# A change to a kernel

A Trainium2 kernel in raw Bass. Each change is traced through the code before it is run; then its result is given, and at the end why.

## The inputs

The reference program's inputs, by name, type and shape:

~~~text
x: float32 [4, 512, 128]
ctx_1024: float32 [4, 32, 128]
L0_attn_gate_w: float32 [128, 1, 7]
L0_attn_gate_b: float32 [128]
L0_attn_cand_w: float32 [128, 1, 7]
L0_attn_cand_b: float32 [128]
L0_attn_log_decay: float32 [128]
L0_attn_out_w: float32 [128, 128]
L0_attn_out_b: float32 [128]
L0_attn_norm_w: float32 [128]
L0_xattn_ln1_g: float32 [128]
L0_xattn_ln1_b: float32 [128]
L0_xattn_ln2_g: float32 [128]
L0_xattn_ln2_b: float32 [128]
L0_xattn_Wq: float32 [128, 1024]
L0_xattn_Wkv: float32 [128, 2048]
L0_xattn_Wo: float32 [1024, 128]
L0_ffn_Wq: float32 [128, 128]
L0_ffn_bq: float32 [128]
L0_ffn_Wk: float32 [128, 128]
L0_ffn_bk: float32 [128]
L0_ffn_Wv: float32 [128, 128]
L0_ffn_bv: float32 [128]
L0_ffn_Wo: float32 [128, 128]
L0_ffn_bo: float32 [128]
L0_ffn_router_w: float32 [128, 1]
L0_ffn_router_b: float32 [1]
L0_ffn_W1: float32 [4, 128, 512]
L0_ffn_b1: float32 [4, 512]
L0_ffn_W2: float32 [4, 512, 128]
L0_ffn_b2: float32 [4, 128]
L0_ffn_ln1_g: float32 [128]
L0_ffn_ln1_b: float32 [128]
L0_ffn_ln2_g: float32 [128]
L0_ffn_ln2_b: float32 [128]
L1_attn_norm1_w: float32 [128]
L1_attn_norm2_w: float32 [128]
L1_attn_conv_w: float32 [128, 4]
L1_attn_conv_b: float32 [128]
L1_attn_wq: float32 [128, 128]
L1_attn_wk: float32 [128, 128]
L1_attn_wv: float32 [128, 128]
L1_attn_wb: float32 [128, 16]
L1_attn_wa: float32 [128, 16]
L1_attn_wo: float32 [128, 128]
L1_attn_wg: float32 [128, 345]
L1_attn_wu: float32 [128, 345]
L1_attn_wd: float32 [345, 128]
L1_xattn_Wq: float32 [128, 128]
L1_xattn_bq: float32 [128]
L1_xattn_Wk: float32 [128, 128]
L1_xattn_bk: float32 [128]
L1_xattn_Wv: float32 [128, 128]
L1_xattn_bv: float32 [128]
L1_xattn_Wo: float32 [128, 128]
L1_xattn_bo: float32 [128]
L1_ffn_ln1_w: float32 [128]
L1_ffn_ln2_w: float32 [128]
L1_ffn_wqkv: float32 [192, 128]
L1_ffn_wo: float32 [128, 128]
L1_ffn_gate_w: float32 [8, 128]
L1_ffn_w13: float32 [8, 512, 128]
L1_ffn_w2: float32 [8, 128, 256]
~~~

## The kernel

This version passes the check below. Parts that the changes do not touch are left out, as marked.

~~~python
from contextlib import ExitStack
import numpy as np
import concourse.bass as bass
from concourse import mybir
ALU = mybir.AluOpType
ACT = mybir.ActivationFunctionType
AX = mybir.AxisListType
F32 = mybir.dt.float32
I32 = mybir.dt.int32
BF16 = mybir.dt.bfloat16
B, T, D = 4, 512, 128
H, HD = 16, 8
XH, XD = 16, 64
S = 32
KEYS = T + S
# ... lines 16 to 25 left out
CB = 16
# ... lines 27 to 29 left out
OUT_LAG = 8
NEG = -1.0e30
# ... lines 32 to 57 left out
def program(nc, xT, ctxT, vecs, groups, out, stages=6):
    ctx = ExitStack()
    with ctx:
# ... lines 61 to 63 left out
        def sem(name):
            if name not in sem_of:
                sem_of[name] = ctx.enter_context(nc.semaphore(name))
            return sem_of[name]
        vec = sb("vec", NVEC)
        x_cur = sb("x_cur", B * T).rearrange("p (b t) -> p b t", b=B)
        x_aux = sb("x_aux", B * T).rearrange("p (b t) -> p b t", b=B)
        cent = sb("cent", B * T).rearrange("p (b t) -> p b t", b=B)
        dev = sb("dev", B * T).rearrange("p (b t) -> p b t", b=B)
# ... lines 73 to 77 left out
        reg2 = sb("reg2", max(width["wM0"], width["wM1"]))
# ... lines 79 to 82 left out
        wt = {}
# ... lines 84 to 90 left out
        arena = sb("arena", arena_cols)
        ps = ctx.enter_context(nc.psum_tensor("ps", [128, 8, 512], F32))
        def v(name, i=0, n=1):
            c = VEC[name][0] + i
            return vec[:, c:c + n]
        class Carve:
            def __init__(self):
                self.at = 0
            def __call__(self, cols):
                a = arena[:, self.at:self.at + cols]
                self.at += cols
                assert self.at <= arena_cols, self.at
                return a
        ident, ones = wt["ident"], wt["ones"]
        class Norm:
            count = 0
            def __init__(self, chunks, ready, gain=None, bias=None, eps="eps5", mean=True, other_table=False,
                         plus=None, act_squares=(0,)):
# ... lines 109 to 113 left out
            def tmp(self, buf, n):
                _, _, w, slot = self.chunks[n]
                return buf[:, slot, 0:w]
            def centred(self, n):
                src, _, w, slot = self.chunks[n]
                return src if not self.mean else ps[:, slot, 0:w] if n in self.on_act else self.tmp(cent, n)
            def pe_centre(self, e, n):
                src, _, w, slot = self.chunks[n]
# ... lines 122 to 124 left out
                e.matmul(ps[:, slot, 0:w], wt["centre"], src, start=True, stop=True).then_inc(sem("norm_mean"), 1)
# ... lines 126 to 128 left out
                return sem("norm_sq"), self.first_sq + n + 1 - sum(a < n for a in self.on_act)
            def pe_var(self, e, n):
                _, _, w, slot = self.chunks[n]
# ... lines 132 to 134 left out
                e.matmul(ps[:, 4 + slot, 0:w], ones, self.tmp(dev, n), start=True, stop=True).then_inc(sem("norm_var"), 1)
            def act_square(self, e, n):
                e.wait_ge(sem("norm_mean"), self.first_mean + n + 1)
                if self.before:
                    e.wait_ge(sem("norm_done"), self.before)
                e.activation(self.tmp(dev, n), self.centred(n), ACT.Square).then_inc(sem("norm_sq_act"), 1)
            def act_root(self, e, n):
                _, _, w, slot = self.chunks[n]
                e.wait_ge(sem("norm_var"), self.first + n + 1)
                e.activation(self.tmp(dev, n), ps[:, 4 + slot, 0:w], ACT.Ln, bias=v(self.eps)).then_inc(sem("norm_ln"), 1)
                e.wait_ge(sem("norm_ln"), self.first + n + 1)
                e.activation(self.tmp(dev, n), self.tmp(dev, n), ACT.Exp, scale=-0.5).then_inc(sem("norm_dev"), 1)
            def dve_square(self, e, n):
                c = self.centred(n)
# ... lines 149 to 156 stand in the diff
                    e.wait_ge(sem("norm_done"), self.before)
                e.tensor_tensor(self.tmp(dev, n), c, c, ALU.mult).then_inc(sem("norm_sq"), 1)
            def dve_scale(self, e, n):
                dst, c = self.chunks[n][1], self.centred(n)
                e.wait_ge(sem("norm_dev"), self.first + n + 1)
                if self.gain is None:
                    e.tensor_tensor(dst, c, self.tmp(dev, n), ALU.mult).then_inc(sem("norm_done"), 1)
                elif self.bias is None:
                    last = dst if self.plus is None else self.tmp(cent, n)
# ... lines 166 to 179 stand in the diff
                        o = e.scalar_tensor_tensor(out=dst, in0=self.tmp(cent, n), scalar=v(self.bias),
                                                   in1=self.plus[:, n, :], op0=ALU.add, op1=ALU.add)
# ... lines 182 to 198 stand in the diff
                N = len(items)
                for t in range(N + 2):
                    if t == B and t < N:
# ... lines 202 to 228 left out
        def add_norms(*norms):
            items = [(n, b) for n in norms for b in range(len(n.chunks))]
            for n in norms[1:]:
                n.before = norms[0].first
            pe_steps.append(norm_pe(items))
            act_steps.append(norm_act(items))
            dve_steps.append(norm_dve(items))
        def batches(src, dst):
            return [(src[:, b, :], dst[:, b, :], T, b) for b in range(B)]
# ... lines 238 to 240 left out
        final = None
        link_count = [0]
        def link(e, ins):
            link_count[0] += 1
            ins.then_inc(sem("dve_link"), 1)
            e.wait_ge(sem("dve_link"), link_count[0])
# ... lines 247 to 249 left out
        P = TAPS // 2
# ... lines 251 to 267 left out
        n_ctx = make_norm([(ctx_in[:, :], ctx_ln[:, :], B * S, 3)], [(sem("load_ctx"), 16)], gain="x_ln1_g",
                          bias="x_ln1_b", other_table=True)
        def b1_dve(e):
# ... lines 271 to 275 left out
            for n, (acc, w, b0) in enumerate(((cand, "cand_w", 0), (gate, "gate_w", PB))):
                for k in range(TAPS):
                    src = x_pad[:, b0:, k:k + T]
# ... lines 279 to 316 left out
        def b1_pe(e):
# ... lines 318 to 326 left out
                i.then_inc(sem("b1_gate"), 1)
            norm_pe([(n_ctx, 0)])(e)
# ... lines 329 to 335 stand in the diff
        act_steps.append(b1_act)
        dve_steps.append(b1_dve)
        n1 = make_norm(batches(y1, x_aux), counted("b1_y"), gain="norm_w", eps="eps_attn", mean=False, plus=x_cur)
        n2 = make_norm(batches(x_aux, x_cur), [n1.done(b) for b in range(B)], act_squares=(0, 2))
        n_lat = make_norm(batches(x_cur, x_aux), [n2.done(b) for b in range(B)], gain="x_ln2_g", bias="x_ln2_b")
        add_norms(n1, n2, n_lat)
        if stages >= 2:
            b1_done = n2.done(B - 1)
            Wq, Wkv, Wo = wt["Wq"], wt["Wkv"], wt["Wo"]
            XP, XPAIRS, XHALF = B * 8, B * 32, KEYS // 2
# ... lines 346 to 353 left out
            x_vc = c(B * XH * XD).rearrange("p (b n) -> p b n", b=B)
# ... lines 355 to 366 left out
            def v_at(i):
                b, hp, r = i // 32, i // 4 % 8, i % 4
                if b + 1 < B and hp >= 2 and r == 1:
                    return b + 1, hp - 2
# ... lines 371 to 376 stand in the diff
            for i in range(XPAIRS + 7):
                r, n = i % 4, i // 4 + 1
                if r == 1:
                    if out_at(i) is not None:
# ... lines 381 to 386 stand in the diff
                        uses7.append(("k", n))
# ... lines 388 to 400 stand in the diff
                    if at7[use] > 1:
                        e.wait_ge(sem("bank7_read"), at7[use] - 1)
                def proj(what, n):
                    b, hp = divmod(n, 8)
                    e.wait_ge(*n_lat.done(b))
# ... lines 406 to 411 stand in the diff
                             start=True, stop=True).then_inc(sem("v_proj"), 1)
                def scores(P):
# ... lines 414 to 416 left out
                    e.wait_ge(sem("bank7_read"), at7["k", n])
                    e.wait_ge(sem("ctx_keys"), n + 1)
# ... lines 419 to 455 left out
                        i.then_inc(sem("pv_done"), 1)
# ... lines 457 to 487 left out
                for i in range(XPAIRS + 7):
# ... lines 489 to 494 left out
                    if r == 2:
                        if out_at(i - 1) is not None:
                            out(out_at(i - 1), 1)
                        elif n < XP:
                            proj("q", n)
                    if r == 3:
# ... lines 501 to 506 stand in the diff
                        transposes(i - 2)
                    if r == 3 and 0 <= (i - 7) // 4 < XP:
                        pv((i - 7) // 4, (0, 1))
                    if r == 0 and 0 <= (i - 8) // 4 < XP:
                        pv((i - 8) // 4, (2, 3))
                    if r == 1:
                        if out_at(i) is not None:
                            out(out_at(i), 0)
# ... lines 515 to 522 stand in the diff
                    e.wait_ge(sem("v_proj"), count + 1)
                    if b >= 2:
                        e.wait_ge(sem("pv_done"), 8 * (b - 1))
                    return e.copy(x_vv[:, b % 2, k, a * 512:a * 512 + 512], ps[:, bank, :])
                def exp(P, r):
# ... lines 528 to 530 left out
                    at_ = 2 * P % 4 + r
                    e.activation(prob_of(P, r).rearrange("p (a k) -> p a k", a=2), score_banks(r), ACT.Exp,
                                 bias=x_neg[:, at_:at_ + 1], accum_out=x_sums[:, at_:at_ + 1]).then_inc(sem("exp_done"), 1)
# ... lines 534 to 537 left out
                        e.wait_ge(sem("pv_done"), n - 1)
# ... lines 539 to 544 left out
                for m in range(2 * B):
                    b, a = divmod(m, 2)
                    e.wait_ge(sem("ctx_k_proj"), 9 + m)
                    e.copy(x_vc[0:2 * S, b, a * 512:a * 512 + 512], ps[0:2 * S, m % 4, :]).then_inc(sem("ctx_k_read"), 1)
                for j in range(8):
                    v_copy(0, j, 4 + j % 2, j).then_inc(sem("v_read"), 1)
                for i in range(XPAIRS + 2):
# ... lines 552 to 557 stand in the diff
                    if i >= 2:
                        evacuate(i - 2, 0)
                        evacuate(i - 2, 1)
            def b2_dve(e):
# ... lines 562 to 569 left out
                def normalise(P):
                    at_ = 2 * P % 4
# ... lines 572 to 577 left out
                    e.wait_ge(sem("bank7_written"), qk_before["q", n] + 1)
                    if n >= 2:
                        e.wait_ge(sem("scored"), (n - 1) * 8)
                    e.tensor_scalar(x_qq[:, n % 2, :], ps[:, 7, :], 0.125, None, ALU.mult).then_inc(sem("bank7_read"), 1)
                def k_read(n):
                    e.wait_ge(sem("bank7_written"), qk_before["k", n] + 1)
                    for r in range(2):
                        i = e.tensor_copy(x_kt[64 * r:64 * r + 64, n % 2, MAIN[r]:MAIN[r] + T], ps[64 * r:64 * r + 64, 7, :])
                    i.then_inc(sem("bank7_read"), 1)
                def pv_read(g):
                    e.wait_ge(sem("pv_done"), g + 1)
                    if g >= 8 and g % 8 == 0:
                        e.wait_ge(sem("b2_out"), g // 8)
                    e.tensor_copy(ot_of(g % 8), ps[:, 7, :]).then_inc(sem("bank7_read"), 1)
                def ctx_read(g):
                    e.wait_ge(sem("ctx_turned"), 4 * g + 4)
                    if g >= 2:
                        e.wait_ge(sem("pv_done"), g - 1)
                    e.tensor_copy(x_ptc[0:2 * S, g % 2, :], ps[0:2 * S, 6, :]).then_inc(sem("ctx_probs"), 1)
# ... lines 597 to 602 stand in the diff
                    r, n = i % 4, i // 4 + 1
                    if r == 3 and n < XP:
                        (q_read if late(i) else k_read)(n)
                    if i < XPAIRS:
                        neg_max(i, 0)
# ... lines 608 to 613 stand in the diff
                        elif n < XP:
# ... lines 615 to 621 left out
            def b2_pool(e):
                e.wait_ge(*b1_done)
                for n in range(XP):
# ... lines 625 to 628 left out
                    for r in range(2):
                        at_ = T * (1 - r)
# ... lines 631 to 644 stand in the diff
            S1, S2 = 3, 2
            ROWS = 9 * HD
# ... lines 647 to 664 stand in the diff
            rs = stat[:, 0:16]
            ot = cent[:, 0, :]
            scr = nc.dram_tensor(tag + "_parts", (B, 2, 5 * HD, H * T), BF16, kind="Internal").ap()
            (score, max_done, score2, exp_done, m_split, m_rows, part_done, written, b7_read, split_q, split_k,
             parts_out) = (
                sem(f"{tag}_{x}") for x in ("score", "max", "score2", "exp", "m_split", "m_rows", "part", "written",
                                            "b7_read", "split_q", "split_k", "parts_out"))
# ... lines 672 to 684 stand in the diff
                if G % 4 == 0 and G // 4 + 1 < B and u % 3 == 0 and 3 <= u < 3 + 3 * NQ:
                    uses.append(("qk", G // 4 + 1, u // 3 - 1))
                if G % 4 == 0 and G // 4 < B and u == 15:
                    uses.append(("v", G // 4, 0))
# ... lines 689 to 692 left out
            at7 = {u: n_ + 1 for n_, u in enumerate(uses)}
            def keys(u):
                return (u % 4 + 1) * 128 if causal else T
            def pe(e):
                e.wait_ge(sem("load_" + load), 16)
                mats = [wt[w] for w in ([wq, rope[0], wk, rope[1]] if rope else [wq, wk])]
                def qk(b, j):
                    if b:
                        e.wait_ge(*src_ready[b])
                        e.wait_ge(b7_read, at7["qk", b, j] - 1)
                    else:
                        e.wait_ge(*src_ready[j])
                    e.matmul(ps[:, 7 if b else 4 + j, :], mats[j], src[:, b, :], start=True,
                             stop=True).then_inc(written, 1)
                def pv(n_):
# ... lines 708 to 710 left out
                    if p == 0:
                        e.wait_ge(b7_read, at7["v", b, 0])
                        if G:
                            e.wait_ge(raw_turned, groups_0 + G)
                    q0 = p * 128 if causal else 0
                    for j in range(4):
                        i = e.matmul(ps[32 * j:32 * j + 32, 5, q0:T], vv[:, b % 2, p, G % 4 * 4 + j, :],
                                     p_t[:, n_ % 2 * 4 + j, q0:T], start=(p == 0), stop=(p == 3),
                                     skip_group_check=True)
                    i.then_inc(part_done, 1)
                def out(b):
# ... lines 722 to 759 stand in the diff
                                         start=False, stop=True, skip_group_check=True)
# ... lines 761 to 775 left out
                    if G % 4 == 0 and G // 4 < B and u == 15:
                        b = G // 4
                        e.wait_ge(b7_read, at7["v", b, 0] - 1)
# ... lines 779 to 781 left out
                        i.then_inc(written, 1)
                    g, r = raw_group(step)
                    if r == 5 and g >= 0 and g % 4 == 3 and g < NG - 1:
# ... lines 785 to 795 stand in the diff
                            e.wait_ge(m_rows, 16 * (G - 2))
                        e.copy(m_sb[:, (G - 1) % 2, :], ps[0:12, 6, :]).then_inc(m_copied, 1)
                    if u == 8 and 1 <= G <= NG:
# ... lines 799 to 805 stand in the diff
                        e.wait_ge(score2, m + 1)
                        if m >= 8:
                            e.wait_ge(part_done, (m - 8) // 4 + 1)
                        q0 = u // 4 * 128 if causal else 0
                        e.activation(p_t[:, m % 8, q0:T], ps[:, S1 + m % S2, q0:T], ACT.Exp).then_inc(exp_done, 1)
            def split(e, b, which):
# ... lines 812 to 820 stand in the diff
                        else:
                            e.wait_ge(s_, base + step)
                            if step == 1:
                                i = e.tensor_tensor(rest, x, part[:, 0, :], ALU.subtract)
                            elif step == 2:
                                i = e.tensor_copy(part[:, 1, :], rest)
                            else:
                                i = e.tensor_tensor(part[:, 2, :], rest, part[:, 1, :], ALU.subtract)
                        i.then_inc(s_, 1)
            def dve(e):
                def qk(b, j):
                    e.wait_ge(written, at7["qk", b, j])
                    if b and j == 0:
                        e.wait_ge(split_q, 4 * b)
                        e.wait_ge(split_k, 4 * b)
                    bank = ps[:, 7 if b else 4 + j, :]
                    if rope:
                        e.scalar_tensor_tensor(out=dev[:, j, :], in0=bank, scalar=SC if j < 2 else 1.0,
                                               in1=wt["sin" if j % 2 else "cos"], op0=ALU.mult,
                                               op1=ALU.mult).then_inc(b7_read, 1)
                        if j % 2:
                            e.wait_ge(b7_read, at7["qk", b, j])
                            e.tensor_tensor(dev[:, j - 1, :], dev[:, j - 1, :], dev[:, j, :],
                                            ALU.add).then_inc(qk_ready, 1)
                    else:
                        if j == 0:
                            i = e.tensor_scalar(dev[:, 0, :], bank, v("f_bq"), SC, ALU.add, ALU.mult)
                        else:
                            i = e.tensor_scalar(dev[:, 2, :], bank, v("f_bk"), None, ALU.add)
                        i.then_inc(b7_read, 1)
                        e.wait_ge(b7_read, at7["qk", b, j])
                        e.nop().then_inc(qk_ready, 1)
                def total(b):
                    e.wait_ge(written, at7["out", b, 0])
# ... lines 855 to 859 left out
                    o.then_inc(b7_read, 1)
                def turn_back(b):
                    e.wait_ge(comb_done, groups_0 + 4 * (b + 1))
# ... lines 863 to 873 stand in the diff
                            e.wait_ge(m_split, 4 * (G - 1))
                        e.tensor_reduce(nm[:, G % 2, u // 4, u % 4:u % 4 + 1], ps[:, step % S1, 0:keys(u)], AX.X,
# ... lines 876 to 895 left out
                    if G % 4 == 1 and G // 4 < B and u == 0:
# ... lines 897 to 903 left out
                        if bias_v:
                            bias = wt[bias_v].rearrange("p (h d) -> p h d", h=H).unsqueeze(1).to_broadcast(
# ... lines 906 to 911 left out
            def pool(e):
# ... lines 913 to 931 left out
                def combine(g):
                    e.wait_ge(rs_done, groups_0 + g + 1)
                    if g % 4 == 0 and g:
                        e.wait_ge(ot_done, batches_0 + g // 4)
                    e.tensor_tensor(comb[:, :, 8 * (g % 4):8 * (g % 4) + 8], turned[:, g % 2, :, 0:HD],
                                    rs.unsqueeze(2).to_broadcast([128, 16, HD]), ALU.mult).then_inc(comb_done, 1)
                for G in range(NG + 3):
# ... lines 939 to 942 left out
                    if G % 4 < 2 and G // 4 + 1 < B:
                        split(e, G // 4 + 1, (G % 4,))
            def pack(e, b, w, hg):
# ... lines 946 to 952 stand in the diff
                    for i, ready in ((0, 1), (1, 3), (2, 4)):
                        for w in range(2):
# ... lines 955 to 974 stand in the diff
            pool_steps.append(pool)
# ... lines 976 to 983 stand in the diff
            mask = c(2 * 4 * T).rearrange("p (a e t) -> p a e t", a=2, e=4)
# ... lines 985 to 988 left out
            NI = E0 * C0
            def moe_pe(e):
                e.wait_ge(sem("load_wM0"), 16)
                def route(b):
                    e.wait_ge(*n3.done(b))
                    if b == 0:
                        e.wait_ge(*n3.done(3))
# ... lines 996 to 1018 left out
            def moe_act(e):
                for n in range(B * NI):
# ... lines 1021 to 1023 left out
                    e.activation(act_r[:, n % 4, :], ps[:, n % 4, :], ACT.Relu,
                                 bias=v("f_b1", n % NI)).then_inc(sem("relu_done"), 1)
# ... lines 1026 to 1066 left out
                        link(e, e.tensor_copy(wt_bf[:, 128:256], wt["causal"]))
# ... lines 1068 to 1084 left out
        def gated(tag, per, rows, src, src_done, w_gate, w_up, w_down, act_r, weight=None, load=None, weight_ready=None,
                  extra=None):
# ... lines 1087 to 1152 left out
        if stages >= 4:
# ... lines 1154 to 1167 left out
            M = B * NB
# ... lines 1169 to 1531 left out
        if stages >= 5:
# ... lines 1533 to 1607 left out
            def b5_dve(e):
# ... lines 1609 to 1619 left out
                def heads(b):
# ... lines 1621 to 1625 left out
                def total(b):
                    e.wait_ge(sem("b5_out"), b + 1)
                    e.scalar_tensor_tensor(out=x_aux[:, b, :], in0=ps[:, 6 + b % 2, :], scalar=v("c_bo"),
                                           in1=x_cur[:, b, :], op0=ALU.add, op1=ALU.add).then_inc(sem("b5_sum"), 1)
                hs = lambda x: x.unsqueeze(2).to_broadcast([128, H, S])
                for n_ in range(N5 + 8):
                    if n_ < N5:
# ... lines 1633 to 1638 left out
                        e.tensor_tensor(pc[:, a, :, :], score, hs(st5[:, 0, a, :]),
                                        ALU.subtract).then_inc(sem("b5_shift"), 1)
                    if 1 <= n_ <= N5:
                        m, a = n_ - 1, (n_ - 1) % 4
                        e.wait_ge(sem("b5_exp"), B + m + 1)
                        link(e, e.tensor_reduce(st5[:, 1, a, :], pc[:, a, :, :], AX.X, ALU.add))
                        e.reciprocal(st5[:, 2, a, :], st5[:, 1, a, :]).then_inc(sem("b5_recip"), 1)
                    if n_ >= 9 and (n_ - 9) % 4 == 0:
                        heads((n_ - 9) // 4)
                    if n_ >= 11 and (n_ - 11) % 4 == 0:
                        total((n_ - 11) // 4)
            def b5_pool(e):
                for n_ in range(N5):
                    a = n_ % 4
                    e.wait_ge(sem("b5_recip"), n_ + 1)
                    e.tensor_tensor(pc[:, a, :, :], pc[:, a, :, :],
                                    st5[:, 2, a, :].unsqueeze(2).to_broadcast([128, H, S]),
                                    ALU.mult).then_inc(sem("b5_prob"), 1)
            pool_steps.append(b5_pool)
            pe_steps.append(b5_pe)
# ... lines 1659 to 1661 left out
            final = n
        if stages >= 6:
            n6 = make_norm(batches(x_cur, x_aux), [final.done(b) for b in range(B)], gain="m_ln1_w", mean=False)
            add_norms(n, n6)
            b6_res = narrow(1, x_aux, [n6.done(b) for b in range(B)], x_aux, "b6", "wF", "m_q", "m_k", "m_v", "m_wo",
                            rope=("m_qr", "m_kr"))
# ... lines 1668 to 1840 left out
    parts = w.shape[:axis] + (H, HD) + w.shape[axis + 1:]
# ... lines 1842 to 1844 left out
    one = lambda a: np.asarray(a).reshape(-1, 1)
# ... lines 1846 to 1866 left out
    for n, (_, w) in VEC.items():
# ... lines 1868 to 1894 left out
    causal = np.where(np.arange(128)[None, :] > np.arange(128)[:, None], f(NEG), f(0))
# ... lines 1896 to 1937 left out
~~~

## The check

Each version is built for the chip and then run in the instruction-level simulator with its race detector on. The run must end, and the outputs must be finite and agree with the reference within bounds. A version can fail by a data race, a semaphore race, a deadlock, NaN or inf, wrong values, a read of memory that it has not written, or a refusal by the build. The simulator fills memory that was never written with NaN and refuses most reads of bytes that still belong to an earlier tile. The race detector takes semaphore waits and drains, with what follows from them, as order. Queue order serves between TensorE's matmuls and transposes, except in the row-tile case below; on another engine it does not order a compute instruction's write after an earlier compute instruction's read, whatever the distance. It also counts as data races, when nothing orders them, two engines on one PSUM bank and 32-partition quadrant, reads included; two matmuls from different row tiles of one tiling mode into one bank and quadrant; and two Pool instructions in which different Q7 cores both read or both write the same 16 partitions, the cores being counted from each operand's start partition. A wait on an engine's compute instruction covers its earlier compute instructions. Most reads of SBUF or PSUM bytes last written under another tensor's name are refused, padding included.

## Change 1, to the kernel above

~~~diff
--- before.py
+++ after.py
@@ -149,8 +149,7 @@
                 _, _, w, slot = self.chunks[n]
                 if self.mean:
                     e.wait_ge(sem("norm_mean"), self.first_mean + n + 1)
-                    e.tensor_copy(c, ps[:, slot, 0:w]).then_inc(sem("norm_cent"), 1)
-                    e.wait_ge(sem("norm_cent"), self.first_cent + n + 1 - sum(a < n for a in self.on_act))
+                    link(e, e.tensor_copy(c, ps[:, slot, 0:w]))
                 else:
                     e.wait_ge(*self.ready[n])
                 if self.before:
@@ -166,14 +165,12 @@
                     o = e.scalar_tensor_tensor(out=last, in0=c, scalar=v(self.gain), in1=self.tmp(dev, n), op0=ALU.mult,
                                                op1=ALU.mult)
                     if self.plus is not None:
-                        o.then_inc(sem("norm_scaled"), 1)
-                        e.wait_ge(sem("norm_scaled"), self.scaled + n + 1)
+                        link(e, o)
                         o = e.tensor_tensor(dst, self.tmp(cent, n), self.plus[:, n, :], ALU.add)
                     o.then_inc(sem("norm_done"), 1)
                 else:
-                    e.scalar_tensor_tensor(out=self.tmp(cent, n), in0=c, scalar=v(self.gain), in1=self.tmp(dev, n),
-                                           op0=ALU.mult, op1=ALU.mult).then_inc(sem("norm_scaled"), 1)
-                    e.wait_ge(sem("norm_scaled"), self.scaled + n + 1)
+                    link(e, e.scalar_tensor_tensor(out=self.tmp(cent, n), in0=c, scalar=v(self.gain),
+                                                   in1=self.tmp(dev, n), op0=ALU.mult, op1=ALU.mult))
                     if self.plus is None:
                         o = e.tensor_scalar(dst, self.tmp(cent, n), v(self.bias), None, ALU.add)
                     else:
@@ -182,17 +179,15 @@
                     o.then_inc(sem("norm_done"), 1)
             def done(self, n):
                 return sem("norm_done"), self.first + n + 1
-        counts = {x: 0 for x in ("mean", "scaled", "act", "sq", "cent")}
+        counts = {x: 0 for x in ("mean", "act", "sq")}
         def make_norm(*a, **k):
             n = Norm(*a, **k)
             N, A = len(n.chunks), len(n.on_act)
-            n.first_mean, n.scaled, n.before = counts["mean"], counts["scaled"], n.first
-            n.first_act, n.first_sq, n.first_cent = counts["act"], counts["sq"], counts["cent"]
+            n.first_mean, n.before = counts["mean"], n.first
+            n.first_act, n.first_sq = counts["act"], counts["sq"]
             counts["mean"] += N if n.mean else 0
-            counts["cent"] += N - A if n.mean else 0
             counts["act"] += A
             counts["sq"] += N - A
-            counts["scaled"] += N if n.bias is not None or n.plus is not None else 0
             return n
         def norm_pe(items):
             def f(e):
@@ -329,7 +324,7 @@
             for b in range(B):
                 e.wait_ge(sem("b1_scan"), b + 1)
                 if b == B - 1:
-                    e.wait_ge(sem("norm_cent"), 1)
+                    e.wait_ge(sem("norm_sq"), 1)
                 e.matmul(ps[:, b, :], wt["out_w"], hid[:, b, :], start=True, stop=True).then_inc(sem("b1_proj"), 1)
         pool_steps.append(b1_pool)
         pe_steps.append(b1_pe)
@@ -371,6 +366,13 @@
                 if b + 1 < B and hp in (4, 5) and r == 3:
                     return b + 1, hp + 2
                 return None
+            EARLY = dict(zip(((2, 1), (3, 1), (4, 1), (4, 3), (5, 1), (6, 1), (6, 3), (7, 1)),
+                             (("m", 0), ("s", 0), ("fq", 0), ("fk", 0), ("m", 1), ("s", 1), ("m", 2), ("s", 2))))
+            f_scr = reg2[:, 2048 + 2048:6144].rearrange("p (s t) -> p s t", s=4)
+            f_cent, f_dev = x_vc[:, 2, 0:T], x_vc[:, 2, T:2 * T]
+            f_normed, f_squared, f_rooted = sem("f_normed"), sem("f_squared"), sem("f_rooted")
+            def early_at(i):
+                return EARLY.get((i // 4 % 8, i % 4)) if i // 32 == B - 1 else None
             def late(i):
                 return out_at(i - i % 4 + 1) is not None
             uses7 = [("q", 0), ("k", 0)]
@@ -381,6 +383,8 @@
                         uses7.append(("out", out_at(i)))
                     elif v_at(i):
                         uses7.append(("v",) + v_at(i))
+                    elif early_at(i):
+                        uses7.append(early_at(i))
                 if r == 2 and n < XP:
                     uses7.append(("q", n))
                     if not late(i):
@@ -388,13 +392,15 @@
                 if r == 3:
                     if v_at(i):
                         uses7.append(("v",) + v_at(i))
+                    elif early_at(i):
+                        uses7.append(early_at(i))
                     if late(i) and n < XP:
                         uses7.append(("k", n))
                     if 0 <= (i - 7) // 4 < XP:
                         uses7.append(("pv", (i - 7) // 4))
             at7 = {u: n_ + 1 for n_, u in enumerate(uses7)}
-            assert len(at7) == len(uses7) == 3 * XP + B + 8 * (B - 1)
-            qk_before = {u: n_ for n_, u in enumerate([u for u in uses7 if u[0] in "qk"])}
+            assert len(at7) == len(uses7) == 3 * XP + B + 8 * B
+            qk_before = {u: n_ for n_, u in enumerate([u for u in uses7 if u[0] in ("q", "k", "m", "s", "fq", "fk")])}
             v_before = {u: 8 + n_ for n_, u in enumerate([u for u in uses7 if u[0] == "v"])}
             def b2_pe(e):
                 def free7(use):
@@ -406,6 +412,20 @@
                     free7((what, n))
                     e.matmul(ps[:, 7, :], (Wq if what == "q" else Wkv)[:, hp * 128:hp * 128 + 128], x_aux[:, b, :],
                              start=True, stop=True).then_inc(sem("bank7_written"), 1)
+                def early(use):
+                    kind, b = use
+                    free7(use)
+                    if kind == "m":
+                        e.wait_ge(sem("bank7_read"), at7["out", b])
+                        lhs, rhs = wt["centre"], x_aux[:, b, :]
+                    elif kind == "s":
+                        e.wait_ge(f_squared, b + 1)
+                        lhs, rhs = ones, f_dev
+                    else:
+                        e.wait_ge(sem("load_wC"), 16)
+                        e.wait_ge(f_normed, b + 1)
+                        lhs, rhs = wt["f_Wq" if kind == "fq" else "f_Wk"], x_cur[:, b, :]
+                    e.matmul(ps[:, 7, :], lhs, rhs, start=True, stop=True).then_inc(sem("bank7_written"), 1)
                 def v_proj(b, j, bank):
                     k, a = divmod(j, 2)
                     e.matmul(ps[:, bank, :], x_aux[:, b, k * 128:k * 128 + 128], Wkv[:, 1024 + a * 512:1536 + a * 512],
@@ -501,6 +521,8 @@
                         if v_at(i):
                             free7(("v",) + v_at(i))
                             v_proj(*v_at(i), 7)
+                        elif early_at(i):
+                            early(early_at(i))
                         if late(i) and n < XP:
                             proj("k", n)
                     if 0 <= i - 2 < XPAIRS:
@@ -515,8 +537,25 @@
                         elif v_at(i):
                             free7(("v",) + v_at(i))
                             v_proj(*v_at(i), 7)
+                        elif early_at(i):
+                            early(early_at(i))
                     if r == 2 and n < XP:
                         proj("q" if late(i) else "k", n)
+            def f_root(e, b, written, count, read):
+                e.wait_ge(written, count)
+                e.activation(f_dev, ps[:, 7, :], ACT.Ln, bias=v("eps5")).then_inc(read, 1)
+                e.wait_ge(read, (at7["s", b] if b < B - 1 else 2))
+                e.activation(f_dev, f_dev, ACT.Exp, scale=-0.5).then_inc(f_rooted, 1)
+            def f_square(e, b, written, count, read):
+                e.wait_ge(written, count)
+                if b:
+                    e.wait_ge(f_normed, b)
+                e.tensor_copy(f_cent, ps[:, 7, :]).then_inc(read, 1)
+                e.wait_ge(read, (at7["m", b] if b < B - 1 else 1))
+                e.tensor_tensor(f_dev, f_cent, f_cent, ALU.mult).then_inc(f_squared, 1)
+            def f_scale(e, b):
+                e.wait_ge(f_rooted, b + 1)
+                e.tensor_tensor(x_cur[:, b, :], f_cent, f_dev, ALU.mult).then_inc(f_normed, 1)
             def b2_act(e):
                 def v_copy(b, j, bank, count):
                     k, a = divmod(j, 2)
@@ -552,6 +591,9 @@
                     for v_ in ([v_at(i - 1)] if i % 4 == 2 else [v_at(i)] if i % 4 == 3 else []):
                         if v_:
                             v_copy(*v_, 7, v_before[("v",) + v_]).then_inc(sem("bank7_read"), 1)
+                    if i % 4 == 2 and early_at(i - 1) and early_at(i - 1)[0] == "s":
+                        f_root(e, early_at(i - 1)[1], sem("bank7_written"), qk_before[early_at(i - 1)] + 1,
+                               sem("bank7_read"))
                     if i < XPAIRS:
                         exp(i, 0)
                         exp(i, 1)
@@ -597,6 +639,25 @@
                 def total(b):
                     e.wait_ge(sem("b2_out"), b + 1)
                     e.tensor_tensor(x_aux[:, b, :], ps[:, 7, :], x_cur[:, b, :], ALU.add).then_inc(sem("bank7_read"), 1)
+                def early_read(i):
+                    if i % 4 == 3 and early_at(i - 2) and early_at(i - 2)[0] == "s":
+                        f_scale(e, early_at(i - 2)[1])
+                    for use in ([early_at(i - 1)] if i % 4 == 2 else [early_at(i)] if i % 4 == 3 else []):
+                        if not use:
+                            continue
+                        kind, b = use
+                        count = qk_before[use] + 1
+                        if kind == "m":
+                            e.wait_ge(sem("pv_done"), 24)
+                            f_square(e, b, sem("bank7_written"), count, sem("bank7_read"))
+                        elif kind == "fq":
+                            e.wait_ge(sem("bank7_written"), count)
+                            e.tensor_scalar(f_scr[:, 0, :], ps[:, 7, :], v("f_bq"), HD ** -0.5, ALU.add,
+                                            ALU.mult).then_inc(sem("bank7_read"), 1)
+                        elif kind == "fk":
+                            e.wait_ge(sem("bank7_written"), count)
+                            e.tensor_scalar(f_scr[:, 2, :], ps[:, 7, :], v("f_bk"), None,
+                                            ALU.add).then_inc(sem("bank7_read"), 1)
                 q_read(0)
                 k_read(0)
                 for i in range(XPAIRS + 7):
@@ -608,6 +669,7 @@
                         neg_max(i, 1)
                     if r == 1 and 0 <= (i - 9) // 4 < XP:
                         pv_read((i - 9) // 4)
+                    early_read(i)
                     if r == 2:
                         if out_at(i - 1) is not None:
                             total(out_at(i - 1))
@@ -631,14 +693,18 @@
                         i = e.tensor_copy(x_kt[64 * r:64 * r + 64, n % 2, at_:at_ + S],
                                           x_kc[64 * r:64 * r + 64, hp, b * S:b * S + S])
                     i.then_inc(sem("ctx_keys"), 1)
+                    if n == XP - 2:
+                        e.wait_ge(sem("pv_done"), 16)
+                        e.wait_ge(sem("ctx_keys"), n + 1)
+                        early_split[0](e)
+            early_split = []
             pe_steps.append(b2_pe)
             act_steps.append(b2_act)
             dve_steps.append(b2_dve)
             pool_steps.append(b2_pool)
-            n = make_norm(batches(x_aux, x_cur), [(sem("bank7_read"), at7["out", b]) for b in range(B)])
-            add_norms(n)
-            final = n
-        def narrow(nth, src, src_ready, dst, tag, load, wq, wk, wv, wo, bias_v=None, rope=None):
+            f_written = {x: (sem("bank7_read"), at7[x, 0]) for x in ("fq", "fk")}
+            b2_done = (sem("bank7_read"), at7["out", B - 1])
+        def narrow(nth, src, src_ready, dst, tag, load, wq, wk, wv, wo, bias_v=None, rope=None, early=None):
             causal = rope is not None
             SC = HD ** -0.5
             NG, LAG = B * 4, 32
@@ -647,18 +713,34 @@
             NQ = 4 if rope else 2
             RAW_AT = LAG + PV_AT + 13
             STEPS = 16 * NG + RAW_AT - 4
-            c = Carve()
-            packs = [[c(H * T // 2).bitcast(BF16).rearrange("p (h t) -> p h t", h=H) for _ in range(2)]
-                     for _ in range(2)]
+            QUARTER = 4 * T // 2
+            def tile(x):
+                return x.bitcast(BF16).rearrange("p (h t) -> p h t", h=4)
+            if early is not None:
+                at_ = lambda a, n: arena[:, a:a + n]
+                quarters = [[at_(14592 + QUARTER * n, QUARTER) for n in range(4)]
+                            + [at_(22784 + QUARTER * n, QUARTER) for n in range(2)]
+                            + [reg2[:, 4096 + QUARTER * n:4096 + QUARTER * (n + 1)] for n in range(2)],
+                            [at_(QUARTER * n, QUARTER) for n in range(8)]]
+                p_t, vv, parts, comb = at_(8192, 8 * T), at_(18688, 8 * T), at_(12288, 3 * T), at_(13824, T)
+                turned, m_sb, m_pad, m_rest = at_(25856, 2 * T), at_(26880, T), at_(27392, 48), at_(27440, 16)
+                parts_0, split_scr = at_(22784, 3 * T), f_scr
+            else:
+                c = Carve()
+                quarters = [[c(QUARTER) for _ in range(8)] for _ in range(2)]
+                p_t, vv, parts, comb = c(8 * T), c(8 * T), c(3 * T), c(T)
+                turned, m_sb, m_pad, m_rest = c(2 * T), c(T), c(48), c(16)
+                parts_0, split_scr = parts, dev
+            packs = [[[tile(quarters[a][2 * hg + w]) for hg in range(4)] for a in range(2)] for w in range(2)]
             q_pack, k_pack = packs
-            p_t = c(8 * T).rearrange("p (s t) -> p s t", s=8)
-            vv = c(2 * 4 * H * 32).rearrange("p (a k h n) -> p a k h n", a=2, k=4, h=H)
-            parts = c(2 * 3 * T // 2).bitcast(BF16).rearrange("p (w i t) -> p w i t", w=2, i=3)
-            turned = c(2 * T).rearrange("p (a c r) -> p a c r", a=2, r=32)
-            comb = c(T).rearrange("p (c r) -> p c r", r=32)
-            m_rest = c(16).rearrange("p (h q) -> p h q", h=4)
-            m_pad = c(2 * 24).bitcast(BF16).rearrange("p (a q i h) -> p a q i h", a=2, q=4, i=3)
-            m_sb = c(T).bitcast(BF16).rearrange("p (a t) -> p a t", a=2)[0:12]
+            p_t = p_t.rearrange("p (s t) -> p s t", s=8)
+            vv = vv.rearrange("p (a k h n) -> p a k h n", a=2, k=4, h=H)
+            parts, parts_0 = (x.bitcast(BF16).rearrange("p (w i t) -> p w i t", w=2, i=3) for x in (parts, parts_0))
+            turned = turned.rearrange("p (a c r) -> p a c r", a=2, r=32)
+            comb = comb.rearrange("p (c r) -> p c r", r=32)
+            m_rest = m_rest.rearrange("p (h q) -> p h q", h=4)
+            m_pad = m_pad.bitcast(BF16).rearrange("p (a q i h) -> p a q i h", a=2, q=4, i=3)
+            m_sb = m_sb.bitcast(BF16).rearrange("p (a t) -> p a t", a=2)[0:12]
             ident_bf = wt_bf[:, 0:128]
             ones_row = p_t[0:3, 7, 0:T // 2].bitcast(BF16)
             nm = stat[:, 16:48].rearrange("p (a h q) -> p a h q", a=2, h=4)
@@ -672,13 +754,13 @@
             m_turned, m_copied, raw_turned, rs_done, comb_done, ot_done, qk_ready = (
                 sem(f"narrow_{x}") for x in ("m_turned", "m_copied", "raw_turned", "rs_done", "comb", "ot", "qk_ready"))
             groups_0, batches_0 = nth * NG, nth * B
+            ready_0 = -2 if early is not None else 2 * batches_0 - 2
             packed = [sem(f"packed{hg}") for hg in range(4)]
             ones_set, vv_set, ones_rows = (sem(x) for x in ("ones_set", "vv_set", "ones_rows"))
-            group_w = lambda G: slice(G % 4 * 4, G % 4 * 4 + 4)
             def raw_group(step):
                 g, r = divmod(step - RAW_AT, 16)
                 return g, r
-            uses = [("qk", 0, j) for j in range(NQ)]
+            uses = [("m", B - 1, 0), ("s", B - 1, 0)] if early is not None else [("qk", 0, j) for j in range(NQ)]
             for step in range(STEPS):
                 G, u = step // 16, step % 16
                 g, r = raw_group(step)
@@ -722,38 +804,45 @@
                     e.wait_ge(ot_done, batches_0 + b + 1)
                     e.wait_ge(b7_read, at7["out", b, 0] - 1)
                     e.matmul(ps[:, 7, :], wt[wo], ot, start=True, stop=True).then_inc(written, 1)
-                for j in range(NQ):
+                for j in range(0 if early is not None else NQ):
                     qk(0, j)
                 for step in range(STEPS):
                     G, u = step // 16, step % 16
                     if G < NG:
-                        h, q = G % 4 * 4 + u // 4, u % 4
+                        hg, h, q = G % 4, u // 4, u % 4
                         if u == 0:
                             e.wait_ge(packed[G % 4], 16 * 6 * (batches_0 + G // 4 + 1))
                         if step >= S1:
                             e.wait_ge(max_done, step - S1 + 1)
                         pack = (G // 4) % 2
-                        i = e.matmul(ps[:, step % S1, 0:keys(u)], q_pack[pack][0:ROWS, h, q * 128:q * 128 + 128],
-                                     k_pack[pack][0:ROWS, h, 0:keys(u)], start=True, stop=not causal,
+                        i = e.matmul(ps[:, step % S1, 0:keys(u)], q_pack[pack][hg][0:ROWS, h, q * 128:q * 128 + 128],
+                                     k_pack[pack][hg][0:ROWS, h, 0:keys(u)], start=True, stop=not causal,
                                      skip_group_check=True)
                         if causal:
                             i = e.matmul(ps[:, step % S1, q * 128:q * 128 + 128], wt_bf[:, 0:128], wt_bf[:, 128:256],
                                          start=False, stop=True, skip_group_check=True)
                         i.then_inc(score, 1)
+                    if early is not None and step == 0:
+                        e.wait_ge(*b2_done)
+                        e.matmul(ps[:, 7, :], wt["centre"], x_aux[:, B - 1, :], start=True, stop=True).then_inc(written, 1)
+                    if early is not None and step == 2:
+                        e.wait_ge(f_squared, B)
+                        e.wait_ge(b7_read, 1)
+                        e.matmul(ps[:, 7, :], ones, f_dev, start=True, stop=True).then_inc(written, 1)
                     m = step - LAG
                     if 0 <= m < 16 * NG:
                         G2 = m // 16
-                        h, k = G2 % 4 * 4 + u % 4, u // 4
+                        hg, h, k = G2 % 4, u % 4, u // 4
                         if u == 0:
                             e.wait_ge(m_rows, 16 * (G2 + 1))
                             if G2 == 0:
-                                e.wait_ge(ones_rows, 32 * (nth + 1))
+                                e.wait_ge(ones_rows, 128 * (nth + 1))
                         if m >= S2:
                             e.wait_ge(exp_done, m - S2 + 1)
                         pack = (G2 // 4) % 2
                         q0 = k * 128 if causal else 0
-                        i = e.matmul(ps[:, S1 + m % S2, q0:T], k_pack[pack][0:ROWS + 3, h, k * 128:k * 128 + 128],
-                                     q_pack[pack][0:ROWS + 3, h, q0:T], start=True, stop=not causal,
+                        i = e.matmul(ps[:, S1 + m % S2, q0:T], k_pack[pack][hg][0:ROWS + 3, h, k * 128:k * 128 + 128],
+                                     q_pack[pack][hg][0:ROWS + 3, h, q0:T], start=True, stop=not causal,
                                      skip_group_check=True)
                         if causal:
                             i = e.matmul(ps[:, S1 + m % S2, q0:q0 + 128], wt_bf[:, 128:256], wt_bf[:, 0:128],
@@ -785,11 +874,14 @@
                         out(g // 4)
                 out(B - 1)
             def act(e):
-                e.wait_ge(parts_out, 16 * 8)
-                for hg in range(4):
-                    pack(e, 0, 1, hg)
+                if early is None:
+                    e.wait_ge(parts_out, 16 * 8)
+                    for hg in range(4):
+                        pack(e, 0, 1, hg)
                 for step in range(STEPS):
                     G, u = step // 16, step % 16
+                    if early is not None and step == 2:
+                        f_root(e, B - 1, written, 2, b7_read)
                     if u == 7 and 1 <= G <= NG:
                         e.wait_ge(m_turned, groups_0 + G)
                         if G >= 3:
@@ -799,7 +891,7 @@
                         e.wait_ge(m_copied, groups_0 + G)
                         if G >= 2:
                             e.wait_ge(m_rows, 16 * (G - 1))
-                        e.dma_start(q_pack[(G - 1) // 4 % 2][ROWS:ROWS + 3, group_w(G - 1), :],
+                        e.dma_start(q_pack[(G - 1) // 4 % 2][(G - 1) % 4][ROWS:ROWS + 3, :, :],
                                     m_sb[:, (G - 1) % 2, :]).then_inc(m_rows, 16)
                     m = step - LAG
                     if 0 <= m < 16 * NG:
@@ -812,9 +904,13 @@
                 for step in range(4):
                     for w in which:
                         s_, base = (split_q, split_k)[w], 4 * b
-                        x, rest, part = dev[:, 2 * w, :], dev[:, 2 * w + 1, :], parts[:, w, :, :]
+                        scr_, part = split_scr if b == 0 else dev, (parts if b else parts_0)[:, w, :, :]
+                        x, rest = scr_[:, 2 * w, :], scr_[:, 2 * w + 1, :]
                         if step == 0:
-                            e.wait_ge(qk_ready, 2 * batches_0 + 2 * b + w + 1)
+                            if early is not None and b == 0:
+                                e.wait_ge(*f_written[("fq", "fk")[w]])
+                            else:
+                                e.wait_ge(qk_ready, ready_0 + 2 * b + w + 1)
                             if b:
                                 e.wait_ge(parts_out, 16 * 8 * b)
                             i = e.tensor_copy(part[:, 0, :], x)
@@ -863,11 +959,16 @@
                     if b:
                         e.wait_ge(written, at7["out", b - 1, 0])
                     e.transpose(ot, comb.rearrange("p c r -> p (c r)")).then_inc(ot_done, 1)
-                for j in range(NQ):
-                    qk(0, j)
-                split(e, 0, (0, 1))
+                if early is None:
+                    for j in range(NQ):
+                        qk(0, j)
+                    split(e, 0, (0, 1))
                 for step in range(STEPS):
                     G, u = step // 16, step % 16
+                    if early is not None and step == 1:
+                        f_square(e, B - 1, written, 1, b7_read)
+                    if early is not None and step == 3:
+                        f_scale(e, B - 1)
                     if G < NG:
                         e.wait_ge(score, step + 1)
                         if u == 0 and G >= 2:
@@ -946,7 +1047,7 @@
                 heads = slice(4 * hg, 4 * hg + 4)
                 for j in range(3):
                     r = 8 * j if w else 0
-                    e.dma_start(packs[w][b % 2][24 * j:24 * j + 24, heads, :], scr[b, w, r:r + 24].rearrange(
+                    e.dma_start(packs[w][b % 2][hg][24 * j:24 * j + 24, :, :], scr[b, w, r:r + 24].rearrange(
                         "r (h t) -> r h t", h=H)[:, heads, :]).then_inc(packed[hg], 16)
             def sp(e):
                 for b in range(B):
@@ -955,20 +1056,29 @@
                             e.wait_ge((split_q, split_k)[w], 4 * b + ready)
                             for r in ((i, i + 3) if w and i < 2 else (i,)):
                                 e.dma_start(scr[b, w, 8 * r:8 * r + 8].rearrange("d (h t) -> (d h) t", h=H),
-                                            parts[:, w, i, :]).then_inc(parts_out, 16)
+                                            (parts if b else parts_0)[:, w, i, :]).then_inc(parts_out, 16)
                     e.wait_ge(parts_out, 16 * 8 * (b + 1))
+                    if early is not None and b == 0:
+                        e.wait_ge(sem("pv_done"), 24)
                     for hg in range(4):
                         if b:
                             e.wait_ge(packed[hg], 16 * 6 * (batches_0 + b))
                         if b >= 2:
                             e.wait_ge(score2, 64 * (b - 2) + 16 * (hg + 1))
-                        for w in range(2 if b else 1):
+                        for w in range(2 if b or early is not None else 1):
                             pack(e, b, w, hg)
                     if b == 0:
                         e.wait_ge(ones_set, nth + 1)
                         for a in range(2):
-                            e.dma_start(k_pack[a][ROWS:ROWS + 3, :, :],
-                                        ones_row.unsqueeze(1).to_broadcast([3, H, T])).then_inc(ones_rows, 16)
+                            for hg in range(4):
+                                e.dma_start(k_pack[a][hg][ROWS:ROWS + 3, :, :],
+                                            ones_row.unsqueeze(1).to_broadcast([3, 4, T])).then_inc(ones_rows, 16)
+            if early is not None:
+                def split_0(e):
+                    split(e, 0, (0, 1))
+                    e.wait_ge(split_q, 4)
+                    e.wait_ge(split_k, 4)
+                early.append(split_0)
             pe_steps.append(pe)
             act_steps.append(act)
             dve_steps.append(dve)
@@ -976,8 +1086,8 @@
             sp_steps.append(sp)
             return [(b7_read, at7["out", b, 0]) for b in range(B)]
         if stages >= 3:
-            b3_res = narrow(0, x_cur, [final.done(b) for b in range(B)], x_aux, "b3", "wC", "f_Wq", "f_Wk", "f_Wv", "f_Wo",
-                            bias_v="f_bv")
+            b3_res = narrow(0, x_cur, [(f_normed, b + 1) for b in range(B)], x_aux, "b3", "wC", "f_Wq", "f_Wk", "f_Wv",
+                            "f_Wo", bias_v="f_bv", early=early_split)
             n3 = make_norm(batches(x_aux, x_aux), b3_res, gain="f_ln1_g", bias="f_ln1_b")
             add_norms(n3)
             c = Carve()
~~~

### Trace

1. The hunks in order.
 - `dve_square`: the norm_cent increment and wait become `link` on dve_link.
 - `dve_scale`: norm_scaled becomes `link`.
 - `make_norm`: counters "scaled" and "cent" go.
 - `b1_pe`: waits norm_sq 1 instead of norm_cent 1.
 - b2 tables: `EARLY`, f_scr in reg2[4096:6144], f_cent and f_dev in x_vc[:, 2], semaphores f_normed, f_squared, f_rooted; `uses7` gains eight uses of bank 7.
 - b2 PE `early`; `f_root`, `f_square`, `f_scale`; the calls in b2 ACT and DVE; Pool runs `early_split[0]` at n = XP-2.
 - The norm after b2 goes; b2_done and f_written are new.
 - `narrow`: explicit arena offsets, quarters instead of whole packs, new `uses`, ready_0, ones_rows 128, parts_0, and packing of batch 0 by SP during b2.

2. Does `link` hold its counts? It emits `then_inc(sem("dve_link"), 1)` and waits link_count[0], which rises in emission order. All printed callers run on DVE, so the nth wait meets the nth increment. The read of `tmp(cent, n)` therefore follows its completed write. It closes.

3. Norm_sq 1 in b1_pe: the old wait for norm_cent 1 came just after `norm_pe([(n_ctx, 0)])`, so chunk 0 of n_ctx is squared on DVE and not on ACT. `dve_square` issues the square after the linked copy out of bank 3, so norm_sq 1 covers that read. It closes.

4. Does an early use collide with an out or v use? `early_at` needs i//32 == 3, so i = 105 (m0), 109 (s0), 113 (fq), 115 (fk), 117 (m1), 121 (s1), 123 (m2), 125 (s2). `v_at` needs b+1 < B and gives None there. For b = 0..2 the v uses fill r = 1 of hp 2 to 7, so the out uses lie at hp 0 or 1; pv 23 is entered at i = 99, which puts out(2) at i = 101. The assertion wants 96 + 4 + 32 = 132, that is 24 v plus 8 early. The count agrees.

5. Bank 7 order, at i = 105. PE's early m0 comes after pv 24 of i = 103, whose reader is `pv_read((105 - 9)//4)`; DVE reads m0 at i = 106 before q_read. At i = 115 the uses run k (114), fk, then pv 27; PE issues fk and then pv, and DVE runs k_read, neg_max, then `early_read`. At i = 123: k_read(31), f_scale(1), then the m2 read. Each use has one bank7_read increment (m, fq and fk on DVE, s on ACT). bank7_written counts exactly q, k, m, s, fq, fk, as `qk_before` does. Every next write waits at7-1, so no other increment can meet a wait.

6. Can the early uses deadlock? s0 at PE 109 needs f_squared 1, which DVE gives at 106. ACT's f_root at 110 needs that matmul; f_scale(0) sits at DVE 111. fq at 113 needs f_normed 1. s1 at 121 needs f_squared 2 from DVE 118. m2 needs k 31 read, the first act of DVE 123; s2 at 125 needs f_squared 3 and pv 29 read, at DVE 125. The waits point backwards. Fq also waits load_wC 16; the issue of that load is left out, so whether it may come this early stays open.

7. f_cent and f_dev: who used those bytes? narrow's offsets leave 24832 to 25856 unused, and x_vc has 1024 columns per batch, which fits x_vc at 22784 and batch 2 in that hole (the allocation lines are left out). f_square for m waits pv_done 24, so pv 0 to 23, all of batches 0 to 2, are read. For b >= 1 the copy waits `f_normed, b`, so f_scale(b-1) has read both buffers. ACT's Ln writes f_dev after the s matmul that read it. x_cur[b] is written by f_scale after total(b) on DVE, through f_squared, PE and f_rooted. These close.

8. Pool. At n = 30 it waits pv_done 16 and its own ctx_keys 31, then splits. parts_0 is 22784 to 24320, inside batches 0 and 1 of x_vc, free after pv 15. The ctx_keys operands start at partition 64 r and the split at 0, so the same partitions fall to different Q7 cores. The Trainium skill's GPSIMD page says consecutive Pool instructions are no barrier between cores. The ctx_keys wait before and split_q 4, split_k 4 after order them. Scores of n = 31 start at i = 124, after fk at 115, so Pool is not late for ever.

9. SP packs batch 0 after parts_out 128 and pv_done 24. parts_out 128 needs split counts of 4, so f_scr and parts_0 are finished; quarters 4 and 5 over parts_0 and 6 and 7 over f_scr may then be overwritten. Quarters 0 to 3 are 14592 to 18688, which fits slot 0 of x_vv, free after batch 2; vv at 18688 fits slot 1. Rows 0 to 71 come from pack, 72 to 74 from ones_rows (8 DMAs of 16 = 128) and m_rows. Nothing unwritten is read.

10. narrow's start, nth = 0. PE step 0 writes bank 0; out(3) of b2 stood behind pv 31, hence behind every exp. Then `e.wait_ge(*b2_done)` and m3: written 1. DVE step 1: b7_read 1, f_squared 4. PE step 2: s3, written 2. ACT step 2: b7_read 2, f_rooted 4. DVE step 3: f_normed 4. `uses` starts with these two, so at7 of the first qk use is 3. Nothing in ACT stands before step 2, and PE step 3 needs max_done 1 only. No cycle.

11. qk_ready: for b = 1, w = 0 the wait is -2 + 2 + 0 + 1 = 1, met by the first increment. b3 gives 6 in all; for nth = 1 ready_0 = 6, first wait 7. The counts agree. Pack 1 (arena 0 to 8192) is filled for b = 1 only after qk of batch 1, which PE issues after b2_done.

12. What else did the removed norm order? src_ready[0] formerly came after b2 on DVE and now is f_normed 1, at i = 111. narrow's Pool opening, which sets vv and ones_row, is left out. If it waits src_ready[B-1], f_normed 4 follows b2_done and it is safe; src_ready[0] alone would race with batch 3. Likewise the time of the wM0 load into reg2, where quarters 6 and 7 live through b3, is left out. Neither can be judged from printed lines.

13. Weighing: the printed counts, reuse waits and orders all close. The riskiest new access is the overwriting of x_vc and x_vv inside b2, closed by `e.wait_ge(sem("pv_done"), 24)` and by 16 for parts_0. What remains is the unseen Pool opening and the unseen loads; a fault there would most likely be a data race. The forecast is a pass.

Verdict before the run: it passes the check (chance of passing: 66 in 100).

### Result

The version passed the check. It also gave the right result on a Trainium2 chip.

## Why change 1 passed

A near version failed with a data race:

~~~text
RaceCondition: Serialization hazard (Pool instruction with Q7 core 0 reading SBUF partitions 64-79 then Pool instruction with Q7 core 4 reading SBUF partitions 64-79): the earlier instruction is Pool instruction #74 and engine Pool is only synchronized with Pool instructions through #70 when the current instruction issues; two Q7 cores both reading, or both writing, the same 16 SBUF partitions at the same time can corrupt data and hang the Pool engine (seen on trn2 hardware). Make the Pool engine wait for the earlier instruction's completion before it issues the current one.
Earlier instruction:
[cut]
~~~

From that version to this one (the hunks that bear on the fault; 4 others are left out):

~~~diff
--- before.py
+++ after.py
@@ -696,4 +696,5 @@
                     if n == XP - 2:
                         e.wait_ge(sem("pv_done"), 16)
+                        e.wait_ge(sem("ctx_keys"), n + 1)
                         early_split[0](e)
             early_split = []
@@ -1074,5 +1075,9 @@
                                             ones_row.unsqueeze(1).to_broadcast([3, 4, T])).then_inc(ones_rows, 16)
             if early is not None:
-                early.append(lambda e: split(e, 0, (0, 1)))
+                def split_0(e):
+                    split(e, 0, (0, 1))
+                    e.wait_ge(split_q, 4)
+                    e.wait_ge(split_k, 4)
+                early.append(split_0)
             pe_steps.append(pe)
             act_steps.append(act)
~~~

The likeliest break is on Pool inside b2. Splitting batch 0 moved from DVE to Pool, among key copies whose operands start at partition 64. The rule comes from the message: two Q7 cores must not both read, or both write, the same 16 partitions without a completion wait or an explicit drain between the instructions. Cores count from the operand's start, so core 0 reads 64-79 in `x_kc[64 * r:64 * r + 64, ...]` with r = 1, while core 4 reads them in the split's full-height `e.tensor_copy(part[:, 0, :], x)`.

The near version had no `e.wait_ge(sem("ctx_keys"), n + 1)`. Its message gives that order, core 0 then core 4, so the pair is likely the last n = 30 copy and the split's first copy. In the passing version ctx_keys 31 covers every copy through n = 30. The `f_written` wait cannot stand in: fk is read at i = 115, before the scores of n = 30 use those keys.

`split_0` guards the reverse neighbour, split before the n = 31 copies, with `split_q` 4 and `split_k` 4; removing that alone is not run. Before the change, b2's Pool copies met no split: starts 0 and 64 with 64 partitions each are disjoint, and the batch 0 split ran on DVE.

The trace in hindsight. The forecast was right, and step 8 decided it.

False: step 10, "PE step 3 needs max_done 1 only". `uses` puts ("qk", 1, 0) at u = 3, and that matmul waits f_normed 2 and b7_read 2; both come earlier, so no cycle.

False: step 11, "filled for b = 1 only after qk of batch 1". SP writes rows 72 to 74 of `k_pack[1]` at b = 0, behind `ones_set`.

Steps 4, 7 and 9 lean on left-out lines for out(2) at i = 101 and for the places of x_vc and x_vv. The simulator pass settles for the check the doubts of steps 6 and 12: the wC load, narrow's Pool opening and the wM0 load. The chip run gave the right result.

To carry over. When full-height Pool work is moved among Pool instructions whose operands start at partition 64, check for a completion wait on both sides of it, counting Q7 cores from each operand's start.
